# A change to a kernel

A Trainium2 kernel in Tile. Each change is traced through the code before it is run; then its result is given, and at the end why.

## The inputs

The reference program's inputs, by name, type and shape:

~~~text
L0_attn_x: float32 [16, 256, 128]
L0_attn_W_theta: float32 [32, 128]
L0_attn_W_phi: float32 [32, 128]
L0_attn_W_g: float32 [128, 128]
L0_ffn_w1_w: float32 [512, 128]
L0_ffn_w1_s: float32 [512]
L0_ffn_w2_w: float32 [512, 128]
L0_ffn_w2_s: float32 [512]
L0_ffn_h1_w: float32 [512, 512]
L0_ffn_h1_s: float32 [512]
L0_ffn_h2_w: float32 [512, 512]
L0_ffn_h2_s: float32 [512]
L0_ffn_w3_w: float32 [128, 512]
L0_ffn_w3_s: float32 [128]
L1_attn_W_Q: float32 [128, 128]
L1_attn_W_K: float32 [128, 128]
L1_attn_W_V: float32 [128, 128]
L1_attn_W_O: float32 [128, 128]
L1_ffn_Wr: float32 [8, 128]
L1_ffn_A: float32 [8, 64, 128]
L1_ffn_Bw: float32 [8, 128, 64]
~~~

## The kernel

This version passes the check below.

~~~python
import math
from collections import Counter
from contextlib import ExitStack
import numpy as np
import concourse.bass as bass
import concourse.tile as tile
from concourse import mybir
from concourse.masks import make_causal_mask, make_identity
from concourse._compat import with_exitstack
F32 = mybir.dt.float32
U32 = mybir.dt.uint32
AF = mybir.ActivationFunctionType
ALU = mybir.AluOpType
AX = mybir.AxisListType
PSUM = bass.MemoryType.PSUM
P = 128
B, S, D = 16, 256, 128
NT = B * S // P
GT = 4
TG = GT * P
PATIENCE = 3.0
BATCHES = [2] * 6 + [1] * 4
FIRST = [sum(BATCHES[:g]) for g in range(len(BATCHES))]
NG = len(BATCHES)
HID = 512
KC = HID // P
LAT = 32
NH, DK = 16, 8
NE, RANK = 8, 64
EPS = 1e-5
NEG = -1e30
@with_exitstack
def macaron_kernel(ctx: ExitStack, tc: tile.TileContext, a: dict, out: bass.AP):
    nc = tc.nc
    cst = ctx.enter_context(tc.tile_pool(name="cst", bufs=1))
    lnp = ctx.enter_context(tc.tile_pool(name="lnp", bufs=2))
    act = ctx.enter_context(tc.tile_pool(name="act", bufs=2))
    att = ctx.enter_context(tc.tile_pool(name="att", bufs=2))
    prb = ctx.enter_context(tc.tile_pool(name="prb", bufs=3))
    sml = ctx.enter_context(tc.tile_pool(name="sml", bufs=3))
    ps_s = ctx.enter_context(tc.tile_pool(name="ps_s", bufs=1, space=PSUM))
    ps_f = ctx.enter_context(tc.tile_pool(name="ps_f", bufs=2, space=PSUM))
    ps_m = ctx.enter_context(tc.tile_pool(name="ps_m", bufs=1, space=PSUM))
    ps_o = ctx.enter_context(tc.tile_pool(name="ps_o", bufs=1, space=PSUM))
    x = cst.tile([P, NT, D], F32, name="x")
    xd = a["x"].rearrange("(n p) d -> p n d", p=P)
    def load_x(g):
        ts = slice(2 * FIRST[g], 2 * (FIRST[g] + BATCHES[g]))
        nc.sync.dma_start(x[:, ts, :], xd[:, ts, :])
    def load(name, shape, src, queue):
        t = cst.tile(shape, F32, name=name)
        queue.dma_start(t, src)
        return t
    load_x(0)
    w1T = load("w1T", [P, HID], a["w1T"], nc.scalar)
    w2T = load("w2T", [P, HID], a["w2T"], nc.scalar)
    s1 = load("s1", [P, KC], a["s1"], nc.gpsimd)
    s2 = load("s2", [P, KC], a["s2"], nc.gpsimd)
    g1s = load("g1s", [P, KC], a["g1s"], nc.gpsimd)
    g2s = load("g2s", [P, KC], a["g2s"], nc.gpsimd)
    h1T = load("h1T", [P, KC, HID], a["h1T"].rearrange("(k p) o -> p k o", p=P), nc.sync)
    load_x(1)
    h2T = load("h2T", [P, KC, HID], a["h2T"].rearrange("(k p) o -> p k o", p=P), nc.sync)
    w3s = load("w3s", [P, KC, D], a["w3T"].rearrange("(k p) o -> p k o", p=P), nc.sync)
    s3 = load("s3", [P, D], a["s3"].partition_broadcast(P), nc.sync)
    wth = load("wth", [LAT, D], a["wth"], nc.sync)
    wph = load("wph", [LAT, D], a["wph"], nc.sync)
    wgT = load("wgT", [P, D], a["wgT"], nc.sync)
    wrT = load("wrT", [P, NE], a["wrT"], nc.sync)
    ea = load("ea", [P, KC, D], a["ea"].rearrange("(c p) h -> p c h", p=P), nc.sync)
    ebT = load("ebT", [P, KC, D], a["ebT"].rearrange("(c p) h -> p c h", p=P), nc.sync)
    eid = load("eid", [P, KC], a["eid"], nc.sync)
    for g in range(2, NG):
        load_x(g)
    wqk = load("wqk", [P, 2, D], a["wqk"].rearrange("d (n k) -> d n k", n=2), nc.sync)
    wvT = load("wvT", [P, D], a["wvT"], nc.sync)
    wo = load("wo", [P, 2, D], a["wo"].rearrange("(h p) d -> p h d", p=P), nc.sync)
    cosT = load("cosT", [P, S], a["cosT"], nc.sync)
    sinT = load("sinT", [P, S], a["sinT"], nc.sync)
    qmask = load("qmask", [P, 2], a["qmask"], nc.sync)
    kmask = load("kmask", [P, 4], a["kmask"], nc.sync)
    kone = load("kone", [P, 4], a["kone"], nc.sync)
    mrow = load("mrow", [P, 2], a["mrow"], nc.sync)
    ident = cst.tile([P, P], F32, name="ident")
    make_identity(nc, ident)
    hident = cst.tile([P, P], F32, name="hident")
    nc.gpsimd.tensor_scalar(hident, ident, 0.5, None, ALU.mult)
    causal = cst.tile([P, P], F32, name="causal")
    make_causal_mask(nc, causal, NEG)
    vms, mxs = [], []
    for i in range(2):
        vm = cst.tile([P, GT, 4, 4, 32], F32, name=f"vm{i}")
        nc.gpsimd.memset(vm, 0.0)
        for j in range(4):
            o = 8 + 16 * (j % 2)
            nc.gpsimd.memset(vm.rearrange("p t r j c -> p (t r) j c")[:, :, j, o : o + DK], 1.0)
        vms.append(vm)
        mx = cst.tile([P, 2, P], F32, name=f"mx{i}")
        nc.gpsimd.memset(mx, 0.0)
        mxs.append(mx)
    mhalf = cst.tile([P, GT], F32, name="mhalf")
    nc.gpsimd.memset(mhalf, -0.5)
    pht = cst.tile([P, D], F32, name="pht")
    def fold_w3():
        for k in range(KC):
            nc.vector.scalar_tensor_tensor(w3s[:, k, :], w3s[:, k, :], 0.5, s3, ALU.mult, ALU.mult)
    def fold_rest():
        nc.gpsimd.tensor_scalar(ebT, ebT, 0.5, None, ALU.mult)
        pn = ps_m.tile([P, D], F32, name="pm")
        nc.tensor.matmul(pn, wph, wth, start=True, stop=True)
        nc.vector.tensor_scalar(pht, pn, 1.0 / math.sqrt(D), None, ALU.mult)
    def step(*chain, bank=None, until=None, take=(), free=(), after=None, exps=False):
        return dict(chain=chain, bank=bank, until=until, take=take, free=free, after=after, exps=exps, done=0.0)
    def normed(g):
        n, t0 = 2 * BATCHES[g], 2 * FIRST[g]
        yield step(("DVE", 0.44 * n), ("POOL", 1.3), ("DVE", 0.4 * n), take=("xn",))
        st = sml.tile([P, GT, 6], F32, name="st")
        mv = sml.tile([P, GT, 2], F32, name="mv")
        for t in range(n):
            nc.vector.bn_stats(st[:, t, :], x[:, t0 + t, :])
        for t in range(n):
            nc.vector.bn_aggr(mv[:, t, :], st[:, t, :])
        ve = sml.tile([P, GT], F32, name="ve")
        nc.gpsimd.tensor_scalar(ve[:, :n], mv[:, :n, 1], EPS, None, ALU.add)
        rstd = sml.tile([P, GT], F32, name="rstd")
        nc.gpsimd.tensor_tensor(rstd[:, :n], ve[:, :n], mhalf[:, :n], ALU.pow)
        xn = lnp.tile([P, GT, D], F32, name="xn", bufs=3)
        for t in range(n):
            nc.vector.tensor_scalar(
                xn[:, t, :], x[:, t0 + t, :], mv[:, t, 0:1], rstd[:, t : t + 1], ALU.subtract, ALU.mult
            )
        return xn
    def by_feature(g, xn, keep=False):
        n = 2 * BATCHES[g]
        yield step(
            ("PE", 0.15 * n), ("DVE", 0.17 * n), bank="m", until="DVE", take=("xnT",), free=() if keep else ("xn",)
        )
        pt = ps_m.tile([P, GT, P], F32, name="pm")
        for t in range(n):
            nc.tensor.transpose(pt[:, t, :], xn[:, t, :], ident)
        xnT = lnp.tile([P, TG], F32, name="xnT", bufs=6)
        nc.vector.tensor_copy(xnT[:, : n * P], pt[:, :n, :].rearrange("p t n -> p (t n)"))
        return xnT
    def add_residual(g, po):
        xs = x[:, 2 * FIRST[g] : 2 * (FIRST[g] + BATCHES[g]), :]
        nc.vector.tensor_tensor(xs, xs, po, ALU.add)
    xnTs = {}
    def ahead(g):
        xn = yield from normed(g)
        xnTs[g] = yield from by_feature(g, xn)
    def ffn(g):
        n = 2 * BATCHES[g]
        N = n * P
        yield step(("PE", 0.43 * n), ("ACT", 0.7), ("DVE", 0.8))
        xnT = xnTs.pop(g)
        h = act.tile([P, KC, TG], F32, name="h")
        for c in range(KC):
            if c > 0:
                yield step(
                    ("PE", 0.43 * n), ("ACT", 0.7), ("DVE", 0.8),
                    free=("xnT",) if c == KC - 1 else (),
                )
            pu = ps_f.tile([P, TG], F32, name="pf")
            nc.tensor.matmul(pu[:, :N], w1T[:, c * P : (c + 1) * P], xnT[:, :N], start=True, stop=True)
            pw = ps_f.tile([P, TG], F32, name="pf")
            nc.tensor.matmul(pw[:, :N], w2T[:, c * P : (c + 1) * P], xnT[:, :N], start=True, stop=True)
            sil = act.tile([P, TG], F32, name="sil")
            nc.scalar.activation(sil[:, :N], pu[:, :N], AF.Silu, scale=s1[:, c : c + 1])
            nc.vector.scalar_tensor_tensor(
                h[:, c, :N], pw[:, :N], s2[:, c : c + 1], sil[:, :N], ALU.mult, ALU.mult
            )
        for w, s in ((h1T, g1s), (h2T, g2s)):
            nh = act.tile([P, KC, TG], F32, name="h")
            for c in range(KC):
                yield step(("PE", 0.43 * n))
                ph = ps_f.tile([P, TG], F32, name="pf")
                for k in range(KC):
                    if k == KC // 2:
                        yield step(("PE", 0.43 * n), ("ACT", 0.7))
                    nc.tensor.matmul(
                        ph[:, :N], w[:, k, c * P : (c + 1) * P], h[:, k, :N],
                        start=(k == 0), stop=(k == KC - 1),
                    )
                nc.scalar.activation(nh[:, c, :N], ph[:, :N], AF.Gelu, scale=s[:, c : c + 1])
            h = nh
        for t in range(n):
            yield step(("PE", 1.8), *([("DVE", 0.7)] if t == n - 1 else []), exps=True)
            if t == 0:
                po = ps_f.tile([P, TG], F32, name="pf")
            for k in range(KC):
                nc.tensor.matmul(
                    po[:, t * P : (t + 1) * P], h[:, k, t * P : (t + 1) * P], w3s[:, k, :],
                    start=(k == 0), stop=(k == KC - 1),
                )
        add_residual(g, po[:, :N].rearrange("p (t d) -> p t d", d=D))
    def nonlocal_attn(g):
        nb = BATCHES[g]
        xn = yield from normed(g)
        xnT = yield from by_feature(g, xn, keep=True)
        def product(lhs, rhs, name):
            pp = ps_m.tile([P, 2, D], F32, name="pm")
            for b in range(nb):
                if lhs is None:
                    for t in range(2):
                        v = xn[:, 2 * b + t, :]
                        nc.tensor.matmul(pp[:, b, :], v, v, start=(t == 0), stop=(t == 1))
                else:
                    nc.tensor.matmul(pp[:, b, :], lhs[:, b, :], rhs, start=True, stop=True)
            m = act.tile([P, 2, D], F32, name=name)
            nc.vector.tensor_copy(m[:, :nb], pp[:, :nb])
            return m
        yield step(("PE", 0.45 * nb), ("DVE", 0.2 * nb), bank="m", until="DVE", free=("xn",))
        gram = product(None, None, "gram")
        yield step(("PE", 0.22 * nb), ("DVE", 0.2 * nb), bank="m", until="DVE")
        m = product(gram, pht, "gph")
        yield step(("PE", 0.22 * nb), ("DVE", 0.2 * nb), bank="m", until="DVE")
        m = product(m, wgT, "eff")
        yield step(("PE", 0.45 * nb), ("DVE", 0.35 * nb), bank="m", until="DVE", free=("xnT",))
        po = ps_m.tile([P, GT, D], F32, name="pm")
        for t in range(2 * nb):
            nc.tensor.matmul(po[:, t, :], xnT[:, t * P : (t + 1) * P], m[:, t // 2, :], start=True, stop=True)
        add_residual(g, po[:, : 2 * nb, :])
    def first_tokens(nb, xnT):
        cls = act.tile([P, 2, P], F32, name="cls")
        nc.gpsimd.tensor_copy(
            cls[:, :nb], xnT.rearrange("p (b s) -> p b s", b=2)[:, :nb, 0:1].to_broadcast([P, nb, P])
        )
        return cls
    def gates(nb, cls):
        pl = ps_m.tile([P, nb, NE], F32, name="pm")
        for b in range(nb):
            nc.tensor.matmul(pl[:, b, :], cls[:, b, :], wrT, start=True, stop=True)
        lg = sml.tile([P, nb, NE], F32, name="lg")
        nc.vector.tensor_copy(lg, pl)
        mx = sml.tile([P, nb, 8], F32, name="mx")
        ix = sml.tile([P, nb, 8], U32, name="ix")
        for b in range(nb):
            nc.vector.max(mx[:, b, :], lg[:, b, :])
            nc.vector.max_index(ix[:, b, :], mx[:, b, :], lg[:, b, :])
        ixf = sml.tile([P, nb, 2], F32, name="ixf")
        nc.vector.tensor_copy(ixf, ix[:, :, 0:2])
        wt = sml.tile([P, nb, 2], F32, name="wt")
        nc.vector.tensor_tensor(wt, mx[:, :, 0:2], mx[:, :, 0:1].to_broadcast([P, nb, 2]), ALU.subtract)
        ew = sml.tile([P, nb, 2], F32, name="ew")
        nc.scalar.activation(ew, wt, AF.Exp)
        sm = sml.tile([P, nb], F32, name="sm")
        nc.vector.tensor_reduce(sm, ew, AX.X, ALU.add)
        rs = sml.tile([P, nb], F32, name="rs")
        nc.vector.reciprocal(rs, sm)
        gw = sml.tile([P, nb, 2], F32, name="gw")
        nc.vector.tensor_tensor(gw, ew, rs.unsqueeze(2).to_broadcast([P, nb, 2]), ALU.mult)
        eq = sml.tile([P, nb, 2, KC], F32, name="eq")
        flat = [P, nb * 2, KC]
        nc.vector.tensor_tensor(
            eq.rearrange("p b j c -> p (b j) c"), eid.unsqueeze(1).to_broadcast(flat),
            ixf.rearrange("p b j -> p (b j)").unsqueeze(2).to_broadcast(flat), ALU.is_equal,
        )
        ge = sml.tile([P, nb, 2, KC], F32, name="ge")
        nc.vector.tensor_tensor(
            ge.rearrange("p b j c -> p (b j) c"), eq.rearrange("p b j c -> p (b j) c"),
            gw.rearrange("p b j -> p (b j)").unsqueeze(2).to_broadcast(flat), ALU.mult,
        )
        gs = sml.tile([P, nb, KC], F32, name="gs")
        nc.vector.tensor_tensor(gs, ge[:, :, 0, :], ge[:, :, 1, :], ALU.add)
        return gs
    def experts(g):
        nb = BATCHES[g]
        xn = yield from normed(g)
        xnT = yield from by_feature(g, xn)
        yield step(("POOL", 0.5), take=("gb",))
        cls = first_tokens(nb, xnT)
        yield step(
            ("PE", 0.3 * nb), ("DVE", 2.5), ("ACT", 0.3), ("DVE", 1.2), ("POOL", 1.1 * nb), bank="m", until="PE"
        )
        gs = gates(nb, cls)
        gb = act.tile([P, KC, 2, D], F32, name="gb")
        for b in range(nb):
            nc.gpsimd.tensor_tensor(
                gb[:, :, b, :], ebT, gs[:, b, :].unsqueeze(2).to_broadcast([P, KC, D]), ALU.mult
            )
        yield step(("PE", 0.9 * nb), ("DVE", 0.25 * nb), bank="m", until="DVE", free=("gb",), take=("we",))
        pw = ps_m.tile([P, 2, D], F32, name="pm")
        for c in range(KC):
            nc.tensor.matmul(pw[:, :nb], ea[:, c, :], gb[:, c, :nb], start=(c == 0), stop=(c == KC - 1))
        we = act.tile([P, 2, D], F32, name="we")
        nc.vector.tensor_tensor(we[:, :nb], pw[:, :nb], hident.unsqueeze(1).to_broadcast([P, nb, D]), ALU.add)
        yield step(("PE", 0.45 * nb), ("DVE", 0.35 * nb), bank="m", until="DVE", free=("we", "xnT"))
        po = ps_m.tile([P, GT, D], F32, name="pm")
        for t in range(2 * nb):
            nc.tensor.matmul(po[:, t, :], xnT[:, t * P : (t + 1) * P], we[:, t // 2, :], start=True, stop=True)
        add_residual(g, po[:, : 2 * nb, :])
    def rotary(nb, xnT, n, dst):
        N = nb * S
        pq = ps_f.tile([P, TG], F32, name="pf")
        nc.tensor.matmul(pq[:, :N], wqk[:, n, :], xnT[:, :N], start=True, stop=True)
        rot = []
        for i, tab in enumerate((cosT, sinT)):
            t = att.tile([P, 2, S], F32, name=f"rot{i}", bufs=1)
            nc.vector.tensor_tensor(
                t[:, :nb], pq[:, :N].rearrange("p (b s) -> p b s", b=nb), tab.unsqueeze(1).to_broadcast([P, nb, S]),
                ALU.mult,
            )
            rot.append(t[:, :nb].rearrange("p b s -> p (b s)"))
        swp = att.tile([P, TG], F32, name="swp", bufs=1)
        nc.vector.stream_shuffle(swp[:, :N], rot[1], [i ^ 1 for i in range(32)])
        nc.gpsimd.tensor_tensor(dst[:, :N], rot[0], swp[:, :N], ALU.add)
    def attention(g):
        nb = BATCHES[g]
        N = nb * S
        xn = yield from normed(g)
        xnT = yield from by_feature(g, xn)
        yield step(("PE", 0.45 * nb), ("DVE", 1.1 * nb), ("POOL", 0.65 * nb), take=("rot",))
        kT = att.tile([P, TG], F32, name="kT", bufs=1)
        qT = att.tile([P, TG], F32, name="qT", bufs=1)
        rotary(nb, xnT, 1, kT)
        yield step(("PE", 0.45 * nb), ("DVE", 1.1 * nb), ("POOL", 0.65 * nb))
        rotary(nb, xnT, 0, qT)
        yield step(
            ("PE", 0.45 * nb), ("ACT", 2.0 * nb), ("DVE", 0.8 * nb), bank="m", until="ACT", take=("km",),
            free=("xnT", "rot"),
        )
        pv = ps_m.tile([P, GT, D], F32, name="pm")
        for t in range(2 * nb):
            nc.tensor.matmul(pv[:, t, :], xnT[:, t * P : (t + 1) * P], wvT, start=True, stop=True)
        vm = vms[g % 2]
        nc.scalar.copy(
            vm[:, : 2 * nb].rearrange("p t r (h j) (o c) -> p (t r h) (j o) c", j=2, c=DK)[:, :, 0:7:6, :],
            pv[:, : 2 * nb].rearrange("p t (n j c) -> p (t n) j c", j=2, c=DK),
        )
        km = att.tile([P, 4, TG], F32, name="km")
        for j in range(4):
            nc.scalar.activation(
                km[:, j, :N], kT[:, :N], AF.Identity, bias=kone[:, j : j + 1], scale=kmask[:, j : j + 1]
            )
        qz = att.tile([P, 2, TG], F32, name="qz")
        for v in range(2):
            nc.vector.tensor_scalar(qz[:, v, :N], qT[:, :N], qmask[:, v : v + 1], None, ALU.mult)
        qm = att.tile([P, 2, TG], F32, name="qm")
        def maxima(b, start):
            mx = mxs[(FIRST[g] + b) % 2]
            for j in range(4):
                yield step(("PE", 0.85), ("DVE", 3.4), bank="s", until="DVE", after=start)
                sc = ps_s.tile([P, 4, TG], F32, name="sc")
                for t in range(2):
                    q0 = b * S + t * P
                    for r in range(4):
                        rows = slice(32 * r, 32 * r + 32)
                        nc.tensor.matmul(
                            sc[:, r, t * P : t * P + (t + 1) * P], qz[rows, j % 2, q0 : q0 + P],
                            km[rows, j, b * S : b * S + (t + 1) * P], start=True, stop=True,
                        )
                diag = sc[:, :, : 3 * P].rearrange("p r (n k) -> p r n k", k=P)[:, :, 0::2, :]
                for t in range(2):
                    nc.vector.tensor_tensor(
                        diag[:, :, t, :], diag[:, :, t, :], causal.unsqueeze(1).to_broadcast([P, 4, P]), ALU.add
                    )
                for t in range(2):
                    o = 8 * ((j + 1) % 4)
                    nc.vector.tensor_reduce(
                        mx[:, t, :].rearrange("p (r c) -> p r c", c=32)[:, :, o],
                        sc[:, :, t * P : t * P + (t + 1) * P], AX.X, ALU.max, negate=True,
                    )
            yield step(("PE", 0.35), ("DVE", 1.0), bank="m", until="DVE")
            pt = ps_m.tile([P, 2, P], F32, name="pm")
            for t in range(2):
                nc.tensor.transpose(pt[:, t, :], mx[:, t, :], ident)
            for v in range(2):
                cols = slice(b * S, b * S + S)
                nc.vector.scalar_tensor_tensor(
                    qm[:, v, cols], pt.rearrange("p t q -> p (t q)"), mrow[:, v : v + 1], qz[:, v, cols],
                    ALU.mult, ALU.add,
                )
        def softmax(b, j):
            sc = ps_s.tile([P, 4, TG], F32, name="sc")
            for t in range(2):
                k0 = b * S + t * P
                for r in range(4):
                    rows = slice(32 * r, 32 * r + 32)
                    nc.tensor.matmul(
                        sc[:, r, t * S : t * S + S - t * P], km[rows, j, k0 : k0 + P],
                        qm[rows, j % 2, k0 : b * S + S], start=True, stop=True,
                    )
            pr = prb.tile([P, 4, 3 * P], F32, name="pr")
            nc.scalar.activation(pr, sc[:, :, : 3 * P], AF.Exp)
            diag = pr.rearrange("p r (n k) -> p r n k", k=P)[:, :, 0::2, :]
            for t in range(2):
                nc.gpsimd.affine_select(
                    out=diag[:, :, t, :], in_=diag[:, :, t, :], pattern=[[0, 4], [1, P]], compare_op=ALU.is_ge,
                    fill=0.0, base=0, channel_multiplier=-1,
                )
            return pr
        def values(b, j, pr, po):
            for t in range(2):
                for r in range(4):
                    nc.tensor.matmul(
                        po[32 * r : 32 * r + 32, j // 2, t * P :], vm[:, 2 * b + t, r, j, :],
                        pr[:, r, t * S : t * S + S - t * P],
                        start=(j % 2 == 0 and t == 0), stop=(j % 2 == 1 and t == 1),
                        skip_group_check=True,
                    )
        def output(b, po):
            den = att.tile([P, 16, 32], F32, name="den", bufs=1)
            nc.vector.transpose(den.rearrange("p n c -> p (n c)"), po.rearrange("p h q -> p (h q)"))
            rec = att.tile([P, 16, 2], F32, name="rec")
            nc.vector.reciprocal(rec, den[:, :, 8::16])
            inv = att.tile([P, 2, S], F32, name="inv", bufs=1)
            nc.vector.transpose(
                inv.rearrange("p h (n c) -> p (h n) c", c=32),
                rec.unsqueeze(3).to_broadcast([P, 16, 2, 16]),
            )
            oT = att.tile([P, 2, S], F32, name="oT")
            nc.vector.tensor_tensor(oT, po, inv, ALU.mult)
            return oT
        def project(b, oT):
            py = ps_m.tile([P, 2, D], F32, name="pm")
            for t in range(2):
                for h in range(2):
                    nc.tensor.matmul(
                        py[:, t, :], oT[:, h, t * P : (t + 1) * P], wo[:, h, :], start=(h == 0), stop=(h == 1)
                    )
            xs = x[:, 2 * (FIRST[g] + b) : 2 * (FIRST[g] + b) + 2, :]
            nc.vector.tensor_tensor(xs, xs, py, ALU.add)
        start = yield None
        for b in range(nb):
            yield from maxima(b, start)
        ready = yield None
        for b in range(nb):
            prs, made = {}, {}
            for j in range(5):
                if j < 4:
                    yield step(
                        ("PE", 0.85), ("ACT", 1.5), ("POOL", 1.35), bank="s", until="ACT", exps=True,
                        take=("po",) if j == 0 else (), after=ready,
                    )
                    if j == 0:
                        po = ps_o.tile([P, 2, S], F32, name="po")
                    prs[j] = softmax(b, j)
                    made[j] = yield None
                if j > 0:
                    yield step(("PE", 0.8), after=made[j - 1])
                    values(b, j - 1, prs[j - 1], po)
            last = b == nb - 1
            yield step(("DVE", 2.6), free=("po", "km") if last else ("po",))
            oT = output(b, po)
            yield step(("PE", 0.9), ("DVE", 0.45), bank="m", until="DVE")
            project(b, oT)
    od = out.rearrange("(n p) d -> p n d", p=P)
    def store(g):
        yield step()
        ts = slice(2 * FIRST[g], 2 * (FIRST[g] + BATCHES[g]))
        nc.sync.dma_start(od[:, ts, :], x[:, ts, :])
    def chain(*parts):
        for p in parts:
            yield from p
    class Line:
        def __init__(self, gen, name):
            self.gen, self.name, self.last, self.before, self.over = gen, name, 0.0, 0.0, False
            self.tell(None)
        def tell(self, value):
            try:
                self.next = self.gen.send(value)
                while self.next is None:
                    self.next = self.gen.send(self.last)
            except StopIteration:
                self.next, self.over = None, True
    slots = [(0, 0), (0, 1)] + [p for g in range(NG) for p in ([(1, g)] + ([(0, g + 2)] if g + 2 < NG else []))]
    clock = dict.fromkeys(("PE", "ACT", "DVE", "POOL"), 0.0)
    bank = {"m": 0.0, "s": 0.0, "f": 0.0}
    left = Counter(xn=3, xnT=6, gb=2, we=2, rot=1, km=2, po=1)
    def begin(line):
        n = line.next
        if any(left[r] == 0 for r in n["take"]):
            return None
        t = line.last if n["after"] is None else n["after"]
        if n["exps"] and line is not main and not (main is None or main.next["exps"] or nsteps < 3):
            t += PATIENCE
        if line is main:
            t = line.before
        if n["bank"]:
            t = max(t, bank[n["bank"]])
        return t
    def issue(line):
        n = line.next
        t = line.last if n["after"] is None else n["after"]
        if line is main:
            t = line.before
        if n["bank"]:
            t = max(t, bank[n["bank"]])
        for e, us in n["chain"]:
            t = clock[e] = max(t, clock[e]) + us
            if e == n["until"]:
                bank[n["bank"]] = t
        for r in n["take"]:
            left[r] -= 1
        for r in n["free"]:
            left[r] += 1
        line.before, line.last = line.last, t
        line.tell(None)
    sides = []
    order = list(slots)
    main, main_is = None, None
    aheads = {g: None for g in range(NG)}
    started, nsteps = 0, 0
    while order or main or sides:
        if main is None and order:
            which, g = order[0]
            if (which, g) == slots[0]:
                first = Line(ahead(0), "ahead")
                while not first.over:
                    issue(first)
            if g in xnTs:
                order.pop(0)
                main, main_is = Line(ffn(g), "ffn"), (which, g)
                nsteps = 0
                if order and order[0][0] == 0:
                    sides.insert(0, Line(ahead(order[0][1]), "ahead"))
        ready = []
        for i, l in enumerate(sides):
            b = begin(l)
            if b is not None:
                ready.append((b, i, l))
        now = clock["PE"]
        soon = [r for r in ready if r[0] <= now + 0.05]
        if soon:
            line = min(soon, key=lambda r: r[1])[2]
        elif main is not None and (not ready or begin(main) <= max(now, min(r[0] for r in ready))):
            line = main
        else:
            line = min(ready, key=lambda r: r[:2])[2]
        issue(line)
        if line is main:
            nsteps += 1
            if nsteps == 2 and started == 0:
                started = 1
                fold_w3()
            elif nsteps == 8 and started == 1:
                started = 2
                fold_rest()
            if main.over:
                which, g = main_is
                t = main.last
                if which == 0:
                    new = Line(chain(nonlocal_attn(g), ahead(g)), "nonlocal")
                    sides.insert(0, new)
                else:
                    new = Line(chain(experts(g), attention(g), experts(g), store(g)), "rest")
                    sides.append(new)
                new.last = t
                main = None
        elif line.over:
            sides.remove(line)
def _tables():
    k = np.arange(DK // 2, dtype=np.float32)
    inv_freq = np.float32(10000.0) ** (np.float32(-2.0) * k / np.float32(DK))
    ang = (np.arange(S, dtype=np.float32)[:, None] * inv_freq.astype(np.float32)).astype(np.float32)
    f = np.arange(P)
    pair = (f % DK) // 2
    cos = np.cos(ang)[:, pair].T
    sin = np.sin(ang)[:, pair].T * np.where(f % 2 == 0, 1.0, -1.0)[:, None]
    head = f[:, None] // DK % 4
    qmask = (head % 2 == np.arange(2)[None, :]) / np.sqrt(np.float32(DK))
    kmask = head == np.arange(4)[None, :]
    kone = (head == (np.arange(4)[None, :] + 1) % 4) & (f[:, None] % DK == 0)
    mrow = head % 2 != np.arange(2)[None, :]
    eid = 2 * np.arange(KC)[None, :] + f[:, None] // RANK
    made = {"cosT": cos, "sinT": sin, "qmask": qmask, "kmask": kmask, "kone": kone, "mrow": mrow, "eid": eid}
    return {n: np.ascontiguousarray(v, dtype=np.float32) for n, v in made.items()}
def _by_half(w):
    out = np.zeros((2, 4, 2, 2, DK, D), np.float32)
    out[:, :, :, 0] = w.reshape(4, 2, 2, DK, D).transpose(1, 0, 2, 3, 4)
    return out.reshape(2 * P, D)
def _layout(i):
    cols = lambda s: s.reshape(KC, P).T
    qT, kT = i["L1_attn_W_Q"].T, i["L1_attn_W_K"].T
    return {
        "x": i["L0_attn_x"].reshape(B * S, D),
        "w1T": i["L0_ffn_w1_w"].T,
        "w2T": i["L0_ffn_w2_w"].T,
        "s1": cols(i["L0_ffn_w1_s"]),
        "s2": cols(i["L0_ffn_w2_s"]),
        "g1s": cols(i["L0_ffn_h1_s"]),
        "g2s": cols(i["L0_ffn_h2_s"]),
        "h1T": i["L0_ffn_h1_w"].T,
        "h2T": i["L0_ffn_h2_w"].T,
        "w3T": i["L0_ffn_w3_w"].T,
        "s3": i["L0_ffn_w3_s"],
        "wth": i["L0_attn_W_theta"],
        "wph": i["L0_attn_W_phi"],
        "wgT": i["L0_attn_W_g"].T,
        "wrT": i["L1_ffn_Wr"].T,
        "ea": i["L1_ffn_A"].reshape(NE * RANK, D),
        "ebT": i["L1_ffn_Bw"].transpose(0, 2, 1).reshape(NE * RANK, D),
        "wqk": np.concatenate([qT, kT], axis=1),
        "wvT": i["L1_attn_W_V"].T,
        "wo": _by_half(i["L1_attn_W_O"].T),
    }
def kernel(**inputs):
    import concourse.bacc as bacc
    from concourse.bass_utils import run_bass_kernel_spmd
    nc = bacc.Bacc("TRN2", target_bir_lowering=False, num_devices=1)
    arrays, aps = {}, {}
    laid = {**_layout({k: np.asarray(v) for k, v in inputs.items()}), **_tables()}
    for name, v in laid.items():
        v = np.ascontiguousarray(v)
        arrays[f"in_{name}_dram"] = v
        aps[name] = nc.dram_tensor(
            f"in_{name}_dram", v.shape, mybir.dt.from_np(v.dtype), kind="ExternalInput"
        ).ap()
    out = nc.dram_tensor("out_0_dram", (B * S, D), F32, kind="ExternalOutput").ap()
    with tile.TileContext(nc) as tc:
        macaron_kernel(tc, aps, out)
    r = run_bass_kernel_spmd(nc, [arrays], core_ids=[0])
    return r.results[0]["out_0_dram"].reshape(B, S, D)
~~~

## The check

Each version is built for the chip and then run in the instruction-level simulator with its race detector on. The run must end, and the outputs must be finite and agree with the reference within bounds. A version can fail by a data race, a semaphore race, a deadlock, NaN or inf, wrong values, a read of memory that it has not written, or a refusal by the build. The simulator fills memory that was never written with NaN and refuses most reads of bytes that still belong to an earlier tile. Tile gives a tile its slot at its first write; tiles of one tag take their slots in the order in which the code first writes them, while other ready work may be reordered; a deadlock over slots is found when the kernel is built.

## Change 1, to the kernel above

~~~diff
--- before.py
+++ after.py
@@ -39,9 +39,10 @@
     prb = ctx.enter_context(tc.tile_pool(name="prb", bufs=3))
     sml = ctx.enter_context(tc.tile_pool(name="sml", bufs=3))
     ps_s = ctx.enter_context(tc.tile_pool(name="ps_s", bufs=1, space=PSUM))
-    ps_f = ctx.enter_context(tc.tile_pool(name="ps_f", bufs=2, space=PSUM))
+    ps_f = ctx.enter_context(tc.tile_pool(name="ps_f", bufs=3, space=PSUM))
     ps_m = ctx.enter_context(tc.tile_pool(name="ps_m", bufs=1, space=PSUM))
-    ps_o = ctx.enter_context(tc.tile_pool(name="ps_o", bufs=1, space=PSUM))
+    quad = ps_s.tile([P, 4, TG], F32, name="quad")
+    sc, po = quad[:, :, : 3 * P], quad[:, :, 3 * P :]
     x = cst.tile([P, NT, D], F32, name="x")
     xd = a["x"].rearrange("(n p) d -> p n d", p=P)
     def load_x(g):
@@ -161,8 +162,8 @@
                     free=("xnT",) if c == KC - 1 else (),
                 )
             pu = ps_f.tile([P, TG], F32, name="pf")
+            pw = pu[:, N:] if 2 * N <= TG else ps_f.tile([P, TG], F32, name="pf")
             nc.tensor.matmul(pu[:, :N], w1T[:, c * P : (c + 1) * P], xnT[:, :N], start=True, stop=True)
-            pw = ps_f.tile([P, TG], F32, name="pf")
             nc.tensor.matmul(pw[:, :N], w2T[:, c * P : (c + 1) * P], xnT[:, :N], start=True, stop=True)
             sil = act.tile([P, TG], F32, name="sil")
             nc.scalar.activation(sil[:, :N], pu[:, :N], AF.Silu, scale=s1[:, c : c + 1])
@@ -240,15 +241,11 @@
         ixf = sml.tile([P, nb, 2], F32, name="ixf")
         nc.vector.tensor_copy(ixf, ix[:, :, 0:2])
         wt = sml.tile([P, nb, 2], F32, name="wt")
-        nc.vector.tensor_tensor(wt, mx[:, :, 0:2], mx[:, :, 0:1].to_broadcast([P, nb, 2]), ALU.subtract)
+        nc.vector.tensor_tensor(wt, mx[:, :, 0:2], mx[:, :, 0:2][:, :, ::-1], ALU.subtract)
         ew = sml.tile([P, nb, 2], F32, name="ew")
-        nc.scalar.activation(ew, wt, AF.Exp)
-        sm = sml.tile([P, nb], F32, name="sm")
-        nc.vector.tensor_reduce(sm, ew, AX.X, ALU.add)
-        rs = sml.tile([P, nb], F32, name="rs")
-        nc.vector.reciprocal(rs, sm)
+        nc.scalar.activation(ew, wt, AF.Tanh, scale=0.5)
         gw = sml.tile([P, nb, 2], F32, name="gw")
-        nc.vector.tensor_tensor(gw, ew, rs.unsqueeze(2).to_broadcast([P, nb, 2]), ALU.mult)
+        nc.vector.tensor_scalar(gw, ew, 0.5, 0.5, ALU.mult, ALU.add)
         eq = sml.tile([P, nb, 2, KC], F32, name="eq")
         flat = [P, nb * 2, KC]
         nc.vector.tensor_tensor(
@@ -340,7 +337,6 @@
             mx = mxs[(FIRST[g] + b) % 2]
             for j in range(4):
                 yield step(("PE", 0.85), ("DVE", 3.4), bank="s", until="DVE", after=start)
-                sc = ps_s.tile([P, 4, TG], F32, name="sc")
                 for t in range(2):
                     q0 = b * S + t * P
                     for r in range(4):
@@ -349,7 +345,7 @@
                             sc[:, r, t * P : t * P + (t + 1) * P], qz[rows, j % 2, q0 : q0 + P],
                             km[rows, j, b * S : b * S + (t + 1) * P], start=True, stop=True,
                         )
-                diag = sc[:, :, : 3 * P].rearrange("p r (n k) -> p r n k", k=P)[:, :, 0::2, :]
+                diag = sc.rearrange("p r (n k) -> p r n k", k=P)[:, :, 0::2, :]
                 for t in range(2):
                     nc.vector.tensor_tensor(
                         diag[:, :, t, :], diag[:, :, t, :], causal.unsqueeze(1).to_broadcast([P, 4, P]), ALU.add
@@ -371,7 +367,6 @@
                     ALU.mult, ALU.add,
                 )
         def softmax(b, j):
-            sc = ps_s.tile([P, 4, TG], F32, name="sc")
             for t in range(2):
                 k0 = b * S + t * P
                 for r in range(4):
@@ -381,7 +376,7 @@
                         qm[rows, j % 2, k0 : b * S + S], start=True, stop=True,
                     )
             pr = prb.tile([P, 4, 3 * P], F32, name="pr")
-            nc.scalar.activation(pr, sc[:, :, : 3 * P], AF.Exp)
+            nc.scalar.activation(pr, sc, AF.Exp)
             diag = pr.rearrange("p r (n k) -> p r n k", k=P)[:, :, 0::2, :]
             for t in range(2):
                 nc.gpsimd.affine_select(
@@ -389,18 +384,19 @@
                     fill=0.0, base=0, channel_multiplier=-1,
                 )
             return pr
-        def values(b, j, pr, po):
-            for t in range(2):
+        def values(b, j, pr):
+            for t, n in ((0, 0), (0, 1), (1, 1)):
                 for r in range(4):
+                    c = (t + n) * P
                     nc.tensor.matmul(
-                        po[32 * r : 32 * r + 32, j // 2, t * P :], vm[:, 2 * b + t, r, j, :],
-                        pr[:, r, t * S : t * S + S - t * P],
-                        start=(j % 2 == 0 and t == 0), stop=(j % 2 == 1 and t == 1),
+                        po[32 * r : 32 * r + 32, j // 2 * 2 + n, :], vm[:, 2 * b + t, r, j, :],
+                        pr[:, r, c : c + P],
+                        start=(j % 2 == 0 and t == 0), stop=(j % 2 == 1 and t == n),
                         skip_group_check=True,
                     )
-        def output(b, po):
+        def output(b):
             den = att.tile([P, 16, 32], F32, name="den", bufs=1)
-            nc.vector.transpose(den.rearrange("p n c -> p (n c)"), po.rearrange("p h q -> p (h q)"))
+            nc.vector.transpose(den.rearrange("p (n m) c -> p n (m c)", n=4), po)
             rec = att.tile([P, 16, 2], F32, name="rec")
             nc.vector.reciprocal(rec, den[:, :, 8::16])
             inv = att.tile([P, 2, S], F32, name="inv", bufs=1)
@@ -409,7 +405,9 @@
                 rec.unsqueeze(3).to_broadcast([P, 16, 2, 16]),
             )
             oT = att.tile([P, 2, S], F32, name="oT")
-            nc.vector.tensor_tensor(oT, po, inv, ALU.mult)
+            nc.vector.tensor_tensor(
+                oT.rearrange("p h (n q) -> p (h n) q", n=2), po, inv.rearrange("p h (n q) -> p (h n) q", n=2), ALU.mult
+            )
             return oT
         def project(b, oT):
             py = ps_m.tile([P, 2, D], F32, name="pm")
@@ -432,16 +430,15 @@
                         ("PE", 0.85), ("ACT", 1.5), ("POOL", 1.35), bank="s", until="ACT", exps=True,
                         take=("po",) if j == 0 else (), after=ready,
                     )
-                    if j == 0:
-                        po = ps_o.tile([P, 2, S], F32, name="po")
                     prs[j] = softmax(b, j)
                     made[j] = yield None
-                if j > 0:
-                    yield step(("PE", 0.8), after=made[j - 1])
-                    values(b, j - 1, prs[j - 1], po)
+                if j in (2, 4):
+                    yield step(("PE", 1.6), after=made[j - 1])
+                    values(b, j - 2, prs[j - 2])
+                    values(b, j - 1, prs[j - 1])
             last = b == nb - 1
             yield step(("DVE", 2.6), free=("po", "km") if last else ("po",))
-            oT = output(b, po)
+            oT = output(b)
             yield step(("PE", 0.9), ("DVE", 0.45), bank="m", until="DVE")
             project(b, oT)
     od = out.rearrange("(n p) d -> p n d", p=P)
~~~

### Trace

1. Hunks in order.
   - Pools: `ps_f` goes from 2 to 3 buffers and `ps_o` is removed. One tile `quad` [128, 4, 512] in `ps_s` is split into `sc` (columns 0..383 of each bank) and `po` (columns 384..511).
   - `ffn`: `pw` becomes `pu[:, N:]` when `2 * N <= TG`, otherwise a tile obtained before the first matmul.
   - `gates`: the two-way softmax becomes tanh, with a reversed read of `mx`.
   - `maxima` and `softmax`: the local `sc` tiles go, and `diag` and the Exp use the shared view.
   - `values`: three (t, n) pairs, with output `po[.., j // 2 * 2 + n, :]`.
   - `output`: the transpose and the multiply use [P, 4, 128] views.
   - Main loop: values run in pairs at `j in (2, 4)`, and the `po` allocation goes.

2. PSUM space. `quad` is 4*512*4 = 8192 bytes per partition, so 4 banks. `ps_f` takes 3 banks of 2 KiB. In `ps_m` the largest tile is [P, 4, 128], one bank. 4 + 3 + 1 = 8, exactly the memory. This closes on the count.

3. Names. Does any inner function make `po` or `sc` local by assignment? `ffn`, `nonlocal_attn` and `experts` assign their own `po`. After the removals, `attention` and its helpers assign neither name, so they reach the outer views. The scheduler loop assigns `b`, `t` and `line` but not these two. Closed.

4. `pw` with N = 256 (groups 6 to 9): `pw = pu[:, 256:]` and its matmul writes `pw[:, :256]`, columns 256..511. Its `start=True` clears the bank's bits, but both products are single complete groups, so nothing accumulates later. Silu reads the low half and the DVE multiply reads the high half after `sil`. Could Silu read the bank while PE still writes `pw`? Both halves are one tile in one bank, and Tile orders accesses of different engines to one bank of a tensor. With N = 512, `pu` is still first written before `pw`, so slot order is unchanged, and three slots hold the pair. Closed.

5. `gates`. With m0 ≥ m1, `wt` = (m0-m1, m1-m0). Tanh with scale 0.5, then times 0.5 plus 0.5, is sigmoid of each difference, which is the two-way softmax. `sm` and `rs` had no other reader. Is `mx[:, :, 0:2][:, :, ::-1]` legal? It is a step of -1 within two written elements. The Trainium skill's VectorE page counts a step of ±1 as usable even by a packed mode, so the hardware admits it. Whether the slicing helper takes a negative step is not printed, which leaves a small risk.

6. Score ranges. `maxima` writes 0:128 for t=0 and 128:384 for t=1. `softmax` writes 0:256 and 256:384. All lie within 384. `diag` takes blocks 0 and 2 of 3, the same bytes as before. The Exp input [P, 4, 384] matches `pr` and is fully written. Closed.

7. `values` columns. The pairs are (0,0): `c` = 0; (0,1): `c` = 128; (1,1): `c` = 256. These are key 0/query 0, key 0/query 1 and key 1/query 1 in `pr`. For j=0, bank 0 gets one start and bank 1 gets a start at (0,1), then an add at (1,1). For j=1, bank 0 adds with stop since t == n, and bank 1 adds twice. j=2 and j=3 do the same in banks 2 and 3. Each r writes partitions 32r..32r+31, so all 128 partitions and all four blocks are written before `output`. No element of `po` is unwritten.

8. Now the written-bits. A score matmul writes `sc[:, r, ...]` on 128 partitions with `start=True`, and the PSUM page says this clears the bits of the whole bank in each quadrant touched, including the `po` columns. Does one fall inside an open `po` group? At j=2 the emission is softmax 2, a step, then values 0 and values 1 with no yield between. Softmax 3 follows, then at j=4 values 2 and 3. No other line can emit within a pair, because `issue` runs a line's code from yield to yield. Groups are therefore whole in code order. The old layout, with values split over steps, would have failed here; the pairing removes that.

9. After banks 0 and 1 finish, softmax 3 clears their bits. Is `po` then lost? Only bits are cleared; the data stays readable and no later matmul adds to it. `start` in banks 2 and 3 does not touch banks 0 and 1. The next b begins each group with `start=True` again. Closed.

10. Could the scheduler slide a score matmul of j=3, or another line's `maxima`, into a pair whose second half waits for POOL's `affine_select`? Byte ranges are disjoint, so a byte-only test would permit it. Tile's PSUM tracking is by bank within a tensor, and two TensorE instructions there get queue order. Both views belong to `quad`, so the order of the code is kept. This rests on that tracking and is the riskiest point.

11. Cross-engine access. Values 0 and 1 write banks 0 and 1 while Exp 2 may still read them; DVE reads `po` in four banks while another line's `maxima` wants to write them. Each is a pair of different engines in one bank of one tensor, which Tile serializes. It costs overlap only. Between PE writes, score row tile r writes only bank r, and a values matmul has K=128 and occupies all row groups. Before values, Exp 2 also separates it from score 2. Distinct 32-row tiles still never share a bank.

12. `po` ownership. `left` has `po=1`: taken at j=0 of each b, returned at the step before `output(b)`, whose code is emitted in the same `tell`. Another line's j=0 is therefore emitted after the reads. `maxima` of another line touches only `sc` columns. Tile tracks the overwrite of `po` against the DVE reads.

13. `pr` slots. Three buffers. By j=2, pr 0, 1 and 2 are live; values 0 and 1 follow and free two; pr 3 reuses the slot of pr 0. Its earlier readers come first in code and do not depend on softmax 3. The next b begins after values 2 and 3 are emitted. Values 0 needs Exp 2 done, and Exp 2 needs only the third slot. No cycle. `made[1]` and `made[3]` exist when used.

14. `output`. `den` as [P, 4, 128] has block (2h+n)*4+m, equal to the old h*8 + q//32. Each row of 128 is four 32-blocks, so no block straddles a bank. The later transpose in the same function already takes multi-dimensional operands. `oT` and `inv` merge (h n) with strides 256 and 128, so they are regular. The multiply has one PSUM input. Closed.

15. Weighing. No fault is established. The riskiest new access is the score `start=True` in banks that also hold `po` accumulations. It closes by the back-to-back `values(b, j - 2, prs[j - 2])` and `values(b, j - 1, prs[j - 1])`, with bank order kept inside one tile. Left over are wrong values if PE order within a bank were not kept, and a build refusal of `::-1`. The forecast is a pass.

Verdict before the run: it passes the check (chance of passing: 73 in 100).

### Result

The version passed the check.

## Why change 1 passed

A near version produced NaN or inf:

~~~text
NonfiniteError: rec_1374 has 16384 nonfinite elements, 25%
~~~

From that version to this one:

~~~diff
--- before.py
+++ after.py
@@ -433,6 +433,7 @@
                     prs[j] = softmax(b, j)
                     made[j] = yield None
-                if j > 0:
-                    yield step(("PE", 0.8), after=made[j - 1])
+                if j in (2, 4):
+                    yield step(("PE", 1.6), after=made[j - 1])
+                    values(b, j - 2, prs[j - 2])
                     values(b, j - 1, prs[j - 1])
             last = b == nb - 1
~~~

The easiest place to break is the sharing of banks. `quad` puts `sc` and `po` in the same four banks, and the PSUM page states the deciding rule: a `first_mm` matmul clears the written-bits of its whole 2 KiB bank in the quadrants it writes. Each score matmul has `start=True` and writes 128 partitions.

The passing version emits `values(b, j - 2, prs[j - 2])` and `values(b, j - 1, prs[j - 1])` with no yield between them, so in the order of the code no score matmul falls inside an open group.

The near version emits values 0, then softmax 2, then values 1. The score matmuls clear the bits, and values 1, with `start` false, overwrites instead of adding. The ones that `vm` holds for j = 1 start at column 24, and its columns 8 to 15 are zero. Hence `den[:, :, 8::16]` reads 0 at column 8 in the first 8 of its 16 blocks, which are the denominators of the heads of j = 0, and `nc.vector.reciprocal(rec, ...)` gives a nonfinite value.

Values 2 and 3 both follow softmax 3, so the second half likely survives. That makes 8 of 32 entries per partition, the 25% of the message. One `rec` has 128 × 32 = 4096 elements; the next transpose reads it through `to_broadcast([P, 16, 2, 16])`, which is 65536 elements, and a quarter of those is the 16384 of the message.

On a chip. No chip run of this version is shown, and a pass in the simulator leaves that open.

The trace in hindsight. The forecast was right. Step 8 decided it, with the whole-bank clear and the absence of a yield within a pair; the near run confirms the failure that it described for a split pair.

Loosely worded in step 8: "The old layout, with values split over steps, would have failed here". The old layout kept `po` in its own `ps_o` bank, away from score matmuls, and passed. Only the split combined with `quad` fails, and of that combination the sentence is true.

Step 10 holds where it concludes "so the order of the code is kept": two TensorE accesses to one bank of one tensor get queue order only, without a wait, and that order is the order of the code. Step 5 rested on the slicing helper taking `::-1`. The pass settles that the build accepts the reversed read, and that no PE reordering harmed the checked run.

To carry over. When an accumulator is moved into a bank that other matmuls write with `start=True` in the same quadrants, check that every accumulation group is emitted from first to last matmul with none of those writes in between, even though the columns are disjoint.
